# A change to a kernel

A Trainium2 kernel in raw Bass. Each change is traced through the code before it is run; then its result is given, and at the end why.

## The inputs

The reference program's inputs, by name, type and shape:

~~~text
dense_ctx: float32 [2048, 16]
ids: int32 [2048, 32]
tbl_0: float32 [125000, 32]
tbl_1: float32 [1000, 32]
tbl_2: float32 [1000, 32]
tbl_3: float32 [12500, 32]
tbl_4: float32 [1000, 32]
tbl_5: float32 [1000, 32]
tbl_6: float32 [1250, 32]
tbl_7: float32 [1250, 32]
tbl_8: float32 [1250, 32]
tbl_9: float32 [125000, 32]
tbl_10: float32 [12500, 32]
tbl_11: float32 [125000, 32]
tbl_12: float32 [12500, 32]
tbl_13: float32 [12500, 32]
tbl_14: float32 [1250, 32]
tbl_15: float32 [1250, 32]
tbl_16: float32 [1000, 32]
tbl_17: float32 [125000, 32]
tbl_18: float32 [125000, 32]
tbl_19: float32 [12500, 32]
tbl_20: float32 [1250, 32]
tbl_21: float32 [1250, 32]
tbl_22: float32 [1000, 32]
tbl_23: float32 [1250, 32]
tbl_24: float32 [125000, 32]
tbl_25: float32 [125000, 32]
tbl_26: float32 [12500, 32]
tbl_27: float32 [1250, 32]
tbl_28: float32 [1000, 32]
tbl_29: float32 [1250, 32]
tbl_30: float32 [1000, 32]
tbl_31: float32 [1000, 32]
W_top1: float32 [145, 512]
b_top1: float32 [512]
W_top2: float32 [512, 256]
b_top2: float32 [256]
W_top3: float32 [256, 1]
L0_rec_W0: float32 [128, 1024]
L0_rec_b0: float32 [128]
L0_rec_W1: float32 [128, 2048]
L0_rec_b1: float32 [128]
L0_rec_W2: float32 [1, 2048]
L0_rec_b2: float32 [1]
~~~

## The kernel

This version passes the check below. Parts that the changes do not touch are left out, as marked.

~~~python
import concourse.bass as bass
from concourse import mybir
from contextlib import ExitStack
def build(nc, dense_ctx, ids, tables, W_top1, b_top1, W_top2, b_top2, W_top3,
          W0, b0, W1, b1, W2, b2, out):
    f32 = mybir.dt.float32
    f32r = mybir.dt.float32r
    i32 = mybir.dt.int32
    ALU = mybir.AluOpType
    ACT = mybir.ActivationFunctionType
    AX = mybir.AxisListType
    BATCH, F = ids.shape
    D = tables[0].shape[1]
    ND = dense_ctx.shape[1]
    O = W0.shape[0]
    H = O // 2
    P = 128
    NBLK = BATCH // P
    DS = 8
    SPB = D // DS
    NSUP = NBLK * SPB
# ... lines 22 to 49 stand in the diff
            return ctx.enter_context(nc.sbuf_tensor(name, shape, dt))
        def ps(name, shape):
            return ctx.enter_context(nc.psum_tensor(name, shape, f32))
        def sem(name):
            return ctx.enter_context(nc.semaphore(name))
        ids_all = sb("ids_all", [P, NBLK * F], i32)
# ... lines 56 to 77 stand in the diff
        zs = sb("zs", [P, BATCH])
        zsx = sb("zsx", [64, BATCH])
        NPL, NCU = KIND.count(PLAIN), KIND.count(CUT)
# ... lines 81 to 87 stand in the diff
        wt3 = sb("wt3", [P, M2])
        b0c = sb("b0c", [P, 1])
        b1c = sb("b1c", [P, 1])
        b2c = sb("b2c", [4, 1])
        bt1 = sb("bt1", [P, M1])
# ... lines 93 to 99 stand in the diff
        w0p = stage[:, F * F + 2 * H * F:F * F + 2 * H * F + N0 * P]
        h1 = stage[:, 0:M1 * HW].rearrange("p (m c) -> p m c", m=M1)
        h2 = stage[:, M1 * HW:(M1 + M2) * HW].rearrange("p (m c) -> p m c", m=M2)
        y = stage[0:1, (M1 + M2) * HW:(M1 + M2) * HW + BATCH]
        Z0 = ps("Z0", [P, W])
        Z1 = ps("Z1", [P, W])
        TP = ps("TP", [P, 2 * HW])
        G = ps("G", [P, HW])
        S = ps("S", [P, HW])
        ids_in = sem("ids_in")
        w_in = sem("w_in")
        small_in = sem("small_in")
        const_ready = sem("const_ready")
# ... lines 113 to 122 stand in the diff
        t_done = sem("t_done")
        t_evac = sem("t_evac")
        dense_ready = sem("dense_ready")
        plain_done = sem("plain_done")
        raw_done = sem("raw_done")
        high_done = sem("high_done")
        low_done = sem("low_done")
# ... lines 130 to 136 stand in the diff
        zs_low = sem("zs_low")
        zs_high = sem("zs_high")
        g_done = sem("g_done")
        v_done = sem("v_done")
        s_done = sem("s_done")
        r_ready = sem("r_ready")
        r_free = sem("r_free")
        zs_ready = sem("zs_ready")
        top1_done = sem("top1_done")
# ... lines 146 to 151 left out
        def count(kind, n, s, last, p):
            return n * (SPB * KIND.count(kind)) + fixed(kind, s, last, p)
        def fixed(kind, s, last, p):
            l0 = KIND[N1:].count(kind)
            return 2 * l0 + s * KIND.count(kind) + KIND[:p].count(kind) \
                - (l0 if last and s == SPB - 1 else 0)
        def window(s, last, into):
            yield from ((s, p) for p in range(into, STEP if more(s, last) else N1))
            if not (last and s == SPB - 1):
                yield from ((s + 1, p) for p in range(into))
        def more(s, last):
            return not (last and s + 2 >= SPB)
        block = ctx.enter_context(nc.Block())
        @block.sync
        def _(sp):
            sp.dma_start(ids_all[:, :].rearrange("p (n f) -> p n f", f=F),
                         ids.rearrange("(n p) f -> p n f", p=P)).then_inc(ids_in, 16)
            sp.dma_start(w0s, W0).then_inc(w_in, 16)
            sp.dma_start(w1s[0:H, :], W1[H:O, :]).then_inc(w_in, 16)
            sp.dma_start(w1s[H:O, :], W1[0:H, :]).then_inc(w_in, 16)
            loads = [
                (dense_all[:, :].rearrange("p (n f) -> p n f", f=ND),
                 dense_ctx.rearrange("(n p) f -> p n f", p=P)),
                (b0c[:, :], b0.rearrange("(p a) -> p a", a=1)),
# ... lines 176 to 182 stand in the diff
                (wt3[:, :], W_top3.rearrange("(k p) a -> p (k a)", p=P)),
                (bt1[:, :], b_top1.rearrange("(k p) -> p k", p=P)),
                (bt2[:, :], b_top2.rearrange("(k p) -> p k", p=P)),
            ]
# ... lines 187 to 208 stand in the diff
            def held():
                pool.sem_inc(pool_held, 1)
            def gather(m, fields):
                held()
                for f in fields:
                    nc.gpsimd.indirect_dma_start(
                        e_gather[:, f * D:(f + 1) * D], None, tables[f],
# ... lines 216 to 221 stand in the diff
            gather(0, range(F))
            nc.gpsimd.memset(ident[:, :], 0.0).then_inc(pool_step, 1)
            pool.wait_ge(pool_step, 2)
            nc.gpsimd.affine_select(out=ident[:, :], in_=ident[:, :], compare_op=ALU.not_equal,
                                    fill=1.0, base=0, pattern=[[-1, P]], channel_multiplier=1)\
                .then_inc(const_ready, 1)
            nc.gpsimd.memset(zsx[:, :], 0.0).then_inc(const_ready, 1)
            nc.gpsimd.memset(sel4[:, :], 0.0).then_inc(pool_step, 1)
# ... lines 230 to 260 stand in the diff
            def add_direct(rows, count, slot, m, s):
                dst, src = zs[rows, bass.ds(m * P, P)], dsum[rows, slot, :]
                held()
                if s == 0:
                    nc.gpsimd.tensor_copy(dst, src).then_inc(count, 1)
                else:
                    nc.gpsimd.tensor_tensor(dst, dst, src, ALU.add).then_inc(count, 1)
                pool.wait_ge(count, m * SPB + (s + 1))
            def add_both(n, s, last):
                pool.wait_ge(summed, n * SPB + (s + 3))
                add_direct(lo, zs_low, s % 2, n, s)
                if more(s, last):
                    add_direct(hi, zs_high, s % 2, n + (s + 2) // SPB, (s + 2) % SPB)
            def add_layer2(n, s):
                rows = slice(32, 36)
                pool.wait_ge(r_ready, n * SPB + (s + 1))
                if s == 0:
                    held()
                    nc.gpsimd.tensor_copy(acc2[rows, :], r2[rows, :]).then_inc(r_free, 1)
                else:
                    nc.gpsimd.tensor_tensor(acc2[rows, :], acc2[rows, :], r2[rows, :], ALU.add)\
                        .then_inc(r_free, 1)
                pool.wait_ge(r_free, n * SPB + (1 + s + 1))
                if s == SPB - 1:
                    held()
# ... lines 286 to 299 stand in the diff
                        gather(n + 2, SPREAD[s])
                    add_both(n, s, last)
                    add_layer2(n, s)
                return at
            for g in range(2):
                pool.wait_ge(summed, g + 1)
                add_direct(hi, zs_high, g, 0, g)
            with pool.Fori(0, NBLK - 2) as n:
                one_block(n, n * BLOCK + BEGUN, True, True, False)
            at = one_block(NBLK - 2, (NBLK - 2) * BLOCK + BEGUN, True, False, False)
            one_block(NBLK - 1, at, False, False, True)
        @block.scalar
# ... lines 312 to 337 stand in the diff
                nc.scalar.activation(direct[H:O, :], Z0[H:O, :], ACT.Relu,
                                     bias=b0c[H:O, :]).then_inc(d0_ready, 1)
            def high_part(n_before, fix):
                act.wait_ge(raw_done, n_before + (fix + 1))
                act.wait_ge(used[CUT], n_before + (fix + 1))
                nc.scalar.activation(high[:, fix % RING[CUT], :], raw[:, fix % NRAW, :], ACT.Copy)\
                    .then_inc(high_done, 1)
            def high_parts(n, last, tiles):
                for s, p in tiles:
                    if KIND[p] == CUT:
# ... lines 348 to 359 stand in the diff
                evac_z0(g, g, (g + 1) * l0[KIND[-1]], 1 if g else None)
            high_parts(0, False, [(0, p) for p in range(HI_IN)])
            def one_block(n, last):
                for s in range(SPB):
                    g = n * SPB + s
                    tiles = list(window(s, last, HI_IN))
                    lead = HI_IN - PE_IN
                    for p in range(PE_IN, N1):
# ... lines 368 to 377 stand in the diff
                                count(KIND[N1 - 1], n, s, last, N1) + RING[KIND[N1 - 1]])
# ... lines 379 to 386 stand in the diff
                                n * SPB + (s + 2))
                        tiles = tiles[-lead:]
                    high_parts(n, last, tiles)
                    act.wait_ge(s_done, g + 1)
                    act.wait_ge(r_free, g + 1)
                    nc.scalar.activation(r2[32:36, :], S[0:4, 0:QW], ACT.Relu,
                                         bias=b2c[:, :]).then_inc(r_ready, 1)
            with act.Fori(0, NBLK - 1) as n:
                one_block(n, False)
            one_block(NBLK - 1, True)
            with act.Fori(0, BATCH // HW) as c:
                for m in range(M1):
                    act.wait_ge(top1_done, c * M1 + (m + 1))
                    src = (Z0, Z1)[m // 2][:, m % 2 * HW:(m % 2 + 1) * HW]
                    nc.scalar.activation(h1[:, m, :], src, ACT.Relu, bias=bt1[:, m:m + 1])\
                        .then_inc(h1_ready, 1)
                for m in range(M2):
                    act.wait_ge(top2_done, c * M2 + (m + 1))
                    nc.scalar.activation(h2[:, m, :], TP[:, m * HW:(m + 1) * HW], ACT.Relu,
                                         bias=bt2[:, m:m + 1]).then_inc(h2_ready, 1)
                act.wait_ge(top3_done, c + 1)
                nc.scalar.activation(y[:, bass.ds(c * HW, HW)], G[0:1, :], ACT.Copy).then_inc(y_ready, 1)
# ... lines 409 to 483 stand in the diff
                        .then_inc(plain_done, 1)
                    low_part()
                else:
# ... lines 487 to 498 stand in the diff
                                        AX.X, ALU.add).then_inc(summed, 1)
            def tiles_of(n, last, tiles):
# ... lines 501 to 516 stand in the diff
            low_part()
            def one_block(n, last):
                for s in range(SPB):
                    tiles_of(n, last, window(s, last, DVE_IN))
                    low_part()
                    dve.wait_ge(g_done, n * SPB + (s + 1))
                    nc.vector.tensor_tensor(v2[:, :], G[:, 0:QW], xq[:, s, :], ALU.mult)\
                        .then_inc(v_done, 1)
                    dve.wait_ge(d1_ready, n * SPB + (s + 1))
                    if more(s, last):
                        dve.wait_ge(d0_ready, n * SPB + (s + 3))
                        dve.wait_ge(zs_high, n * SPB + (s + 1))
                        sum_direct(slice(0, O), s % 2)
                    else:
                        dve.wait_ge(zs_low, n * SPB + (s - 1))
                        sum_direct(slice(0, H), s % 2)
            with dve.Fori(0, NBLK - 1) as n:
                one_block(n, False)
            one_block(NBLK - 1, True)
        @block.tensor
# ... lines 537 to 544 stand in the diff
            last.then_inc(w_turned, 1)
            for t in range(N1):
                bank = (Z1, TP)[t // 8]
                last = nc.tensor.transpose(bank[:, t % 8 * O:(t % 8 + 1) * O], w1p[:, t * P:(t + 1) * P],
# ... lines 549 to 570 stand in the diff
                kind = KIND[p]
                w = KIND[:p].count(kind)
# ... lines 573 to 578 stand in the diff
                    if done is not None:
                        pe.wait_ge(done, n_before + (fix + 1))
                    for b in range(2):
                        cols = slice(b * HW, (b + 1) * HW)
                        last = nc.tensor.matmul(Z[:, cols], wt[:, w, :], features[:, slot, cols],
# ... lines 584 to 596 stand in the diff
                for t in range(N0):
                    kind = KIND[N1 + t]
# ... lines 599 to 608 stand in the diff
                    pe.wait_ge(z1h_ready, n * SPB + (s + 1))
                if p == N1:
                    pe.wait_ge(d0_ready, n * SPB + (s + 2))
                tile(n * (SPB * KIND.count(KIND[p])), fixed(KIND[p], s, last, p), p)
            for p in range(PE_IN):
                tile_of(0, 0, False, p)
            def one_block(n, last):
                for s in range(SPB):
                    after = (s, N1 + 1) if more(s, last) else (s + 1, 1)
                    for here, p in window(s, last, PE_IN):
                        tile_of(n, here, last, p)
# ... lines 620 to 626 stand in the diff
                    if last and s == SPB - 1:
                        layer2_products(n, s)
                    pe.wait_ge(v_done, n * SPB + (s + 1))
                    nc.tensor.matmul(S[0:4, 0:QW], sel4[:, :], v2[:, :], start=True, stop=True)\
                        .then_inc(s_done, 1)
            with pe.Fori(0, NBLK - 1) as n:
                one_block(n, False)
            one_block(NBLK - 1, True)
            pe.wait_ge(zs_ready, NBLK)
            pe.wait_ge(zs_low, NSUP)
            pe.wait_ge(zs_high, NSUP)
            pe.wait_ge(dense_ready, NBLK)
            pe.wait_ge(z1h_ready, NSUP + 1)
            with pe.Fori(0, BATCH // HW) as c:
                for m in range(M1):
                    dst = (Z0, Z1)[m // 2][:, m % 2 * HW:(m % 2 + 1) * HW]
                    nc.tensor.matmul(dst, wt1a[:, m * P:(m + 1) * P], zs[:, bass.ds(c * HW, HW)],
                                     start=True, stop=False)
                    nc.tensor.matmul(dst, wt1b[:, m * P:(m + 1) * P], zsx[:, bass.ds(c * HW, HW)],
                                     start=False, stop=True).then_inc(top1_done, 1)
                for k in range(M1):
                    pe.wait_ge(h1_ready, c * M1 + (k + 1))
                    for m in range(M2):
                        last = nc.tensor.matmul(TP[:, m * HW:(m + 1) * HW], wt2[:, k, m * P:(m + 1) * P],
# ... lines 651 to 653 left out
                for k in range(M2):
                    pe.wait_ge(h2_ready, c * M2 + (k + 1))
                    last = nc.tensor.matmul(G[0:1, :], wt3[:, k:k + 1], h2[:, k, :],
                                            start=(k == 0), stop=(k == M2 - 1))
                last.then_inc(top3_done, 1)
_INS = (["dense_ctx", "ids"] + [f"tbl_{f}" for f in range(32)]
        + ["W_top1", "b_top1", "W_top2", "b_top2", "W_top3"]
        + [f"L0_rec_{w}" for w in ("W0", "b0", "W1", "b1", "W2", "b2")])
def kernel(**inputs):
# ... lines 663 to 668 left out
    for name in _INS:
        a = _np.ascontiguousarray(inputs[name])
        arrays[f"in_{name}"] = a
        aps[name] = nc.dram_tensor(f"in_{name}", a.shape, _mybir.dt.from_np(a.dtype), kind="ExternalInput").ap()
    batch = inputs["ids"].shape[0]
    out = nc.dram_tensor("out_y", (batch, 1), _mybir.dt.float32, kind="ExternalOutput").ap()
# ... lines 675 to 678 left out
~~~

## The check

Each version is built for the chip and then run in the instruction-level simulator with its race detector on. The run must end, and the outputs must be finite and agree with the reference within bounds. A version can fail by a data race, a semaphore race, a deadlock, NaN or inf, wrong values, a read of memory that it has not written, or a refusal by the build. The simulator fills memory that was never written with NaN and refuses most reads of bytes that still belong to an earlier tile.

## Change 1, to the kernel above

~~~diff
--- before.py
+++ after.py
@@ -22,28 +22,43 @@
     W = DS * P
     HW = W // 2
     QW = W // 4
-    NA, NC, NBJ = F // 8, F // 16, H // 16
+    OFF = (0, 0, F // 2, F // 2)
+    FAR = (3, 7, 11, 15)
+    NX, NH = 4, 4
+    TURN = 4
     T1, T2 = W_top1.shape[1], W_top2.shape[1]
     M1, M2 = T1 // P, T2 // P
-    ARR = [("v", 0, 1), ("v", 2, 3), ("u", 1, 3), ("v", 1, 3)] + [("u", i, i) for i in range(NA)]
-    NS = len(ARR) - NA
-    L0 = [(2, 3), (NS, 0), (NS, 1), (NS + 1, 1), (NS + 2, 1)]
-    L1 = [(i, j) for i in range(NA) for j in range(NBJ)]
+    L1 = [(i, t) for i in range(NX) for t in range(NH)]
+    L0 = [0, None, 1, 2, 3]
     N0, N1 = len(L0), len(L1)
     STEP = N1 + N0
     PLAIN, CUT = 0, 1
-    KIND = [CUT if p % 2 else PLAIN for p in range(N1)] + [PLAIN, PLAIN, CUT, PLAIN, PLAIN]
+    CUTS = (1, 4, 7, 10, 13)
+    FOLD = N1 + L0.index(None)
+    KIND = [CUT if p in CUTS or p == FOLD else PLAIN for p in range(STEP)]
     RING = [3, 3]
     NRAW = 2
     assert all(SPB * KIND.count(k) % RING[k] == 0 for k in (PLAIN, CUT))
     assert SPB * KIND.count(CUT) % NRAW == 0
-    GRP = 1 + 2 * len(ARR) + 1
-    assert GRP % 2 == 0
+    GRP = 2
     PE_IN, DVE_IN, HI_IN = 5, 7, 7
-    AFTER = {PE_IN: [0]} | {PE_IN + 1 + i: [1 + 2 * i, 2 + 2 * i] for i in range(len(ARR))}
-    AFTER[max(AFTER) + 1] = [GRP - 1]
-    assert max(AFTER) < N1
-    ROT = 2 * (NBJ - 1)
+    AFTER = {PE_IN: [0], PE_IN + 1: [1]}
+    def runs(n, f):
+        start = 0
+        for p in range(1, n + 1):
+            if p == n or any(b != a + 1 for a, b in zip(f(p - 1), f(p))):
+                yield start, p - start
+                start = p
+    def x_row(i, p):
+        b, r = divmod(p, 32)
+        return (r + OFF[b] + (FAR[b] if i is None else i)) % F
+    def PIECES(t):
+        k = TURN * t
+        return [(0, k, P - 16), (P - 16, P - 16 + k, 16 - k), (P - k, 0, k)]
+    NPIECES = 3 * (NH - 1)
+    NARR = 1 + 3 + sum(1 for i in L0 if i is not None for b in range(4) for _ in
+                       runs(32, lambda r: (x_row(i, 32 * b + r), x_row(None, 32 * b + r)))) \
+        + sum(1 for i, t in L1 for _ in runs(P, lambda p: (x_row(i, p), (p + TURN * t) % H)))
     ctx = ExitStack()
     with ctx:
         def sb(name, shape, dt=f32):
@@ -56,22 +71,20 @@
         ids_cur = sb("ids_cur", [P, F], i32)
         dense_all = sb("dense_all", [P, NBLK * ND])
         e_gather = sb("e_gather", [P, F * D])
-        e_work = sb("e_work", [P, 2 * F * D], f32r)
-        dense_work = sb("dense_work", [P, ND])
-        x2 = sb("x2", [P, HW], f32r)
-        sel = sb("sel", [P, len(ARR), P], f32r)
-        sel_q = sb("sel_q", [P, 2, P], f32r)
-        xs = sb("xs", [P, NS, W])
-        xa = sb("xa", [P, 2, NA, W])
+        e_work = sb("e_work", [P, D, P])
+        dense_work = sb("dense_work", [P, 32])
+        xs = sb("xs", [P, 2, NX, W])
+        y_arr = sb("y_arr", [P, W])
+        xm = sb("xm", [P, W])
         xq = sb("xq", [P, 4, QW])
-        hb = sb("hb", [P, 2, NBJ, W])
+        hs = sb("hs", [P, 2, NH, W])
         plain = sb("plain", [P, RING[PLAIN], W])
         raw = sb("raw", [P, NRAW, W])
         high = sb("high", [P, RING[CUT], W], f32r)
         low = sb("low", [P, RING[CUT], W], f32r)
         direct = sb("direct", [P, W])
         dsum = sb("dsum", [P, 2, P])
-        z1h = sb("z1h", [P, W])
+        z1h = sb("z1h", [P, HW])
         v2 = sb("v2", [P, QW])
         r2 = sb("r2", [P, QW])
         acc2 = sb("acc2", [P, QW])
@@ -81,7 +94,7 @@
         w_plain = sb("w_plain", [P, NPL, O])
         w_high = sb("w_high", [P, NCU, O], f32r)
         w_low = sb("w_low", [P, NCU, O], f32r)
-        w2t = sb("w2t", [P, F])
+        w2q = sb("w2q", [P, 2, P])
         wt1a = sb("wt1a", [P, T1])
         wt1b = sb("wt1b", [64, T1])
         wt2 = sb("wt2", [P, M1, T2])
@@ -93,7 +106,7 @@
         bt2 = sb("bt2", [P, M2])
         ident = sb("ident", [P, P])
         sel4 = sb("sel4", [P, 4])
-        stage = hb[:, :, :, :].rearrange("p a b c -> p (a b c)")
+        stage = hs[:, :, :, :].rearrange("p a b c -> p (a b c)")
         w0s = stage[:, 0:F * F]
         w1s = stage[:, F * F:F * F + H * F]
         w1p = stage[:, F * F + H * F:F * F + 2 * H * F]
@@ -113,10 +126,9 @@
         pool_step = sem("pool_step")
         gathered = sem("gathered")
         pool_held = sem("pool_held")
-        pe_held = sem("pe_held")
+        sp_held = sem("sp_held")
         e_ready = sem("e_ready")
         w_arranged = sem("w_arranged")
-        sel_ready = sem("sel_ready")
         w_turned = sem("w_turned")
         w_cut = sem("w_cut")
         w_ready = sem("w_ready")
@@ -130,7 +142,9 @@
         used = [sem("plain_used"), sem("cut_used")]
         h_ready = sem("h_ready")
         d0_ready = sem("d0_ready")
-        b_rot = [sem("b_rot0"), sem("b_rot1")]
+        y_in = sem("y_in")
+        x_in = [None] + [sem(f"x_in{i}") for i in range(1, NX)]
+        h_in = [sem("h_in0"), sem("h_in1")]
         z1h_ready = sem("z1h_ready")
         d1_ready = sem("d1_ready")
         summed = sem("summed")
@@ -176,7 +190,6 @@
                 (b1c[0:H, :], b1[H:O].rearrange("(p a) -> p a", a=1)),
                 (b1c[H:O, :], b1[0:H].rearrange("(p a) -> p a", a=1)),
                 (b2c[:, :], b2.rearrange("(p a) -> p a", a=1).to_broadcast([4, 1])),
-                (w2t[H:O, :], W2.rearrange("a (h m) -> (a h) m", m=F)),
                 (wt1a[0:H, :], W_top1[H:2 * H, :]),
                 (wt1a[H:O, :], W_top1[0:H, :]),
                 (wt2[:, :, :], W_top2.rearrange("(k p) n -> p k n", p=P)),
@@ -187,22 +200,66 @@
             for dst, src in loads:
                 sp.dma_start(dst, src, allow_slow_non_contiguous=dst.shape[-1] < 8)\
                     .then_inc(small_in, 16)
-            sp.wait_ge(const_ready, 1)
+            sp.wait_ge(const_ready, 3)
+            w2v = W2.rearrange("a (h m) -> (a h) m", m=F)
+            for q in range(4):
+                half, c = divmod(q, 2)
+                for at, n in runs(F, lambda r: (x_row(0, 32 * q + r),)):
+                    m = x_row(0, 32 * q + at)
+                    sp.dma_start(w2q[half * H:(half + 1) * H, c, 32 * q + at:32 * q + at + n],
+                                 w2v[:, m:m + n]).then_inc(small_in, 16)
             sp.dma_start(wt1b[0:ND, :], W_top1[2 * H + 1:2 * H + 1 + ND, :]).then_inc(small_in, 16)
             sp.dma_start(wt1b[32:36, :], W_top1[2 * H:2 * H + 1, :].to_broadcast([4, T1])).then_inc(small_in, 16)
-            with sp.Fori(0, NSUP // 2) as pair:
-                for slot in range(2):
-                    sp.wait_ge(h_ready, pair * 4 + (2 * slot + 2))
-                    for j in range(1, NBJ):
-                        sp.dma_start(hb[0:P - 16 * j, slot, j, :], hb[16 * j:P, slot, 0, :])\
-                            .then_inc(b_rot[slot], 16)
-                        sp.dma_start(hb[P - 16 * j:P, slot, j, :], hb[0:16 * j, slot, 0, :])\
-                            .then_inc(b_rot[slot], 16)
+            def wait(semaphore, value):
+                sp.wait_ge(semaphore, value)
+                sp.sem_inc(sp_held, 1)
+            def spread_x(slot, m, y_used, x_used):
+                x0 = xs[:, slot, 0, :]
+                wait(t_evac, m * GRP + GRP)
+                y_used()
+                for b in range(4):
+                    src = 64 * (b // 2) + FAR[b]
+                    sp.dma_start(y_arr[32 * b:32 * b + 32, :], x0[src:src + 32, :]).then_inc(y_in, 16)
+                for half in range(2):
+                    sp.dma_start(xm[64 * half:64 * half + 64, :], x0[64 - 64 * half:128 - 64 * half, :])\
+                        .then_inc(y_in, 16)
+                for i in range(1, NX):
+                    x_used(i)
+                    for b in range(4):
+                        src = 64 * (b // 2) + i
+                        sp.dma_start(xs[32 * b:32 * b + 32, slot, i, :], x0[src:src + 32, :])\
+                            .then_inc(x_in[i], 16)
+            def spread_h(slot, m):
+                wait(h_ready, m * 2 + 2)
+                for t in range(1, NH):
+                    for dst, src, n in PIECES(t):
+                        sp.dma_start(hs[dst:dst + n, slot, t, :], hs[src:src + n, slot, 0, :])\
+                            .then_inc(h_in[slot], 16)
+            for m in range(2):
+                def y_used():
+                    if m:
+                        sp.wait_ge(plain_done, KIND[N1:].count(PLAIN))
+                        sp.wait_ge(raw_done, KIND[N1:].count(CUT))
+                spread_x(m, m, y_used, lambda i: None)
+                spread_h(m, m)
+            def one_block(n, last):
+                for s in range(SPB):
+                    if not more(s, last):
+                        continue
+                    def products(p):
+                        wait(plain_done, count(PLAIN, n, s, last, p))
+                        wait(raw_done, count(CUT, n, s, last, p))
+                    spread_x(s % 2, n * SPB + (s + 2), lambda: products(0),
+                             lambda i: products(NH * (i + 1)))
+                    spread_h(s % 2, n * SPB + (s + 2))
+            with sp.Fori(0, NBLK - 1) as n:
+                one_block(n, False)
+            one_block(NBLK - 1, True)
             sp.wait_ge(y_ready, BATCH // HW)
             sp.dma_start(out.rearrange("b a -> a b"), y).then_inc(y_out, 16)
             sp.wait_ge(y_out, 16)
-        NSMALL = 14 * 16
-        READY = SPB + 1
+        NSMALL = (13 + 6) * 16
+        READY = 4
         @block.gpsimd
         def _(pool):
             pool.sem_inc(r_free, 1)
@@ -216,6 +273,8 @@
                         bass.IndirectOffsetOnAxis(ids_cur[:, f:f + 1], 0)).then_inc(gathered, 16)
                 pool.wait_ge(gathered, m * (16 * F) + 16 * (fields[-1] + 1))
             nc.gpsimd.memset(wt1b[:, :], 0.0).then_inc(const_ready, 1)
+            nc.gpsimd.memset(w2q[:, :, :], 0.0).then_inc(const_ready, 1)
+            nc.gpsimd.memset(dense_work[:, :], 0.0).then_inc(const_ready, 1)
             pool.wait_ge(ids_in, 16)
             nc.gpsimd.tensor_copy(ids_cur[:, :], ids_all[:, 0:F]).then_inc(pool_step, 1)
             pool.wait_ge(pool_step, 1)
@@ -230,31 +289,26 @@
             pool.wait_ge(pool_step, 3)
             for q in range(4):
                 nc.gpsimd.memset(sel4[32 * q:32 * q + 32, q:q + 1], 1.0).then_inc(const_ready, 1)
-            eg = e_gather[:, :].rearrange("p (f s h e) -> p s h e f", s=SPB, h=2, e=4)
-            ew = e_work[:, :].rearrange("p (s e h t f) -> p s h e t f", s=SPB, h=2, e=4, t=2)
-            def split(m, at):
-                for sup in range(SPB):
-                    nc.gpsimd.tensor_copy(ew[:, sup, :, :, 0, :], eg[:, sup, :, :, :])\
-                        .then_inc(pool_step, 1)
-                at += SPB
-                pool.wait_ge(pool_step, at)
-                for sup in range(SPB):
-                    nc.gpsimd.tensor_tensor(ew[:, sup, :, :, 1, :], eg[:, sup, :, :, :],
-                                            ew[:, sup, :, :, 0, :].bitcast(f32), ALU.subtract)\
-                        .then_inc(e_ready, 1)
-                nc.gpsimd.tensor_copy(dense_work[:, :], dense_all[:, bass.ds(m * ND, ND)])\
+            eg = e_gather[:, :].rearrange("p (f d) -> p d f", d=D)
+            def arrange(m):
+                for half, first, to in ((0, 0, 0), (1, F // 2, 0), (1, 0, F // 2)):
+                    n = F - first if half == 0 else F // 2
+                    dst = e_work[:, :, 64 * half:64 * half + 64].rearrange("p d (b r) -> p d b r", b=2)
+                    src = eg[:, :, first:first + n].unsqueeze(2).to_broadcast([P, D, 2, n])
+                    nc.gpsimd.tensor_copy(dst[:, :, :, to:to + n], src).then_inc(e_ready, 1)
+                nc.gpsimd.tensor_copy(dense_work[:, 0:ND], dense_all[:, bass.ds(m * ND, ND)])\
                     .then_inc(e_ready, 1)
                 pool.wait_ge(e_ready, m * READY + READY)
-                return at
             def fetch_ids(m, at):
                 nc.gpsimd.tensor_copy(ids_cur[:, :], ids_all[:, bass.ds(m * F, F)])\
                     .then_inc(pool_step, 1)
                 at += 1
                 pool.wait_ge(pool_step, at)
                 return at
-            pool.wait_ge(const_ready, 7)
+            pool.wait_ge(const_ready, 9)
             pool.wait_ge(small_in, NSMALL)
-            at = fetch_ids(1, split(0, 3))
+            arrange(0)
+            at = fetch_ids(1, 3)
             gather(1, range(F))
             BEGUN = at
             lo, hi = slice(0, H), slice(H, O)
@@ -286,14 +340,14 @@
                     nc.gpsimd.tensor_tensor(zsx[rows, bass.ds(n * P, P)], acc2[rows, 0:P],
                                             acc2[rows, P:2 * P], ALU.add).then_inc(zs_ready, 1)
                     pool.wait_ge(zs_ready, n + 1)
-            BLOCK = SPB + 1
+            BLOCK = 1
             SPREAD = {1: range(0, 8), 2: range(8, 20), 3: range(20, F)}
             def one_block(n, at, copy, fetch, last):
                 for s in range(SPB):
                     if s == 1 and copy:
-                        pool.wait_ge(t_done, n * (SPB * GRP) + ((SPB - 1) * GRP + 1))
+                        pool.wait_ge(t_done, n * (SPB * GRP) + SPB * GRP)
                         held()
-                        at = split(n + 1, at)
+                        arrange(n + 1)
                     if s == 1 and fetch:
                         at = fetch_ids(n + 2, at)
                     if fetch and s in SPREAD:
@@ -312,26 +366,20 @@
         def _(act):
             def evac_t(slot, q, gi, n_dense):
                 act.wait_ge(t_done, gi + (q + 1))
-                src = TP[:, q % 2 * HW:(q % 2 + 1) * HW]
-                a, second = divmod(q - 1, 2)
-                half = slice(second * HW, (second + 1) * HW)
-                if q == 0:
-                    dst = x2[:, :]
-                elif q < 1 + 2 * NS:
-                    dst = xs[:, a, half]
-                elif q < GRP - 1:
-                    dst = xa[:, slot % 2, a - NS, half]
-                else:
-                    dst = xq[:, slot % 4, :]
-                    if n_dense is not None:
-                        nc.scalar.activation(zsx[0:ND, bass.ds(n_dense * P, P)],
-                                             src[0:ND, QW:QW + P], ACT.Copy).then_inc(dense_ready, 1)
-                    src = src[:, 0:QW]
-                nc.scalar.activation(dst, src, ACT.Copy).then_inc(t_evac, 1)
+                if q == 0 and n_dense is not None:
+                    nc.scalar.activation(zsx[0:ND, bass.ds(n_dense * P, P)],
+                                         S[32:32 + ND, QW:QW + P], ACT.Copy).then_inc(dense_ready, 1)
+                for c in range(2):
+                    rows = slice(32 * (2 * q + c), 32 * (2 * q + c) + 32)
+                    nc.scalar.activation(xq[rows, slot, :],
+                                         TP[rows, q * HW + c * QW:q * HW + (c + 1) * QW], ACT.Copy)
+                half = slice(q * HW, (q + 1) * HW)
+                nc.scalar.activation(xs[:, slot % 2, 0, half], TP[:, half], ACT.Copy)\
+                    .then_inc(t_evac, 1)
             def evac_z0(slot, g, tiles, sums):
                 act.wait_ge(used[KIND[-1]], tiles + RING[KIND[-1]])
                 for part in range(2):
-                    nc.scalar.activation(hb[part * H:(part + 1) * H, slot, 0, :], Z0[0:H, :], ACT.Relu,
+                    nc.scalar.activation(hs[part * H:(part + 1) * H, slot, 0, :], Z0[0:H, :], ACT.Relu,
                                          bias=b0c[0:H, :]).then_inc(h_ready, 1)
                 if sums is not None:
                     act.wait_ge(summed, sums)
@@ -348,12 +396,10 @@
                         high_part(n * (SPB * KIND.count(CUT)), fixed(CUT, s, last, p))
             act.sem_inc(z1h_ready, 1)
             act.wait_ge(small_in, NSMALL)
-            act.wait_ge(const_ready, 7)
+            act.wait_ge(const_ready, 9)
             l0 = [KIND[N1:].count(k) for k in (PLAIN, CUT)]
             for g in range(2):
                 for q in range(GRP):
-                    if g and q == 1:
-                        act.wait_ge(plain_done, l0[PLAIN])
                     evac_t(g, q, g * GRP, 0 if g == 0 else None)
                 for c in range(l0[CUT]):
                     high_part(0, g * l0[CUT] + c)
@@ -368,10 +414,9 @@
                         if tiles and (more(s, last) or p + lead < N1):
                             high_parts(n, last, [tiles.pop(0)])
                         for q in AFTER.get(p, []) if more(s, last) else []:
-                            i, second = divmod(q - 1 - 2 * NS, 2)
-                            if 0 <= i < NA and second == 0:
+                            if q == 0:
                                 for kind, done in ((PLAIN, plain_done), (CUT, raw_done)):
-                                    act.wait_ge(done, count(kind, n, s, last, NBJ * (i + 1)))
+                                    act.wait_ge(done, count(kind, n, s, last, NH))
                             evac_t((s + 2) % 4, q, n * (SPB * GRP) + (s + 2) * GRP,
                                    n + 1 if s + 2 == SPB else None)
                     act.wait_ge(used[KIND[N1 - 1]],
@@ -379,8 +424,11 @@
                     act.wait_ge(summed, n * SPB + (s + 2))
                     nc.scalar.activation(direct[0:H, :], Z1[0:H, :], ACT.Relu,
                                          bias=b1c[0:H, :]).then_inc(d1_ready, 1)
-                    nc.scalar.activation(z1h[H:O, :], Z1[H:O, :], ACT.Relu,
-                                         bias=b1c[H:O, :]).then_inc(z1h_ready, 1)
+                    for half in range(2):
+                        last_half = nc.scalar.activation(
+                            z1h[half * H:(half + 1) * H, :], Z1[H:O, half * HW:(half + 1) * HW],
+                            ACT.Relu, bias=b1c[H:O, :])
+                    last_half.then_inc(z1h_ready, 1)
                     high_parts(n, last, tiles[:-lead] if more(s, last) else [])
                     if more(s, last):
                         evac_z0(s % 2, n * SPB + (s + 2), count(KIND[-1], n, s, last, STEP),
@@ -409,75 +457,63 @@
         @block.vector
         def _(dve):
             dve.wait_ge(w_in, 3 * 16)
-            w0v = w0s.rearrange("o (a b) -> o a b", b=F)
-            for t, (ua, va) in enumerate(L0):
-                dst = w0p[:, t * P:(t + 1) * P].rearrange("o (u h v) -> o u h v", h=2, v=8)
-                for h in range(2):
-                    a, b = 8 * ARR[ua][1 + h], 8 * ARR[va][1 + h]
-                    one = w0v[:, a:a + 8, b:b + 8]
-                    other = w0v[:, b:b + 8, a:a + 8].rearrange("o v u -> o u v")
+            narranged = 0
+            nc.vector.memset(w0p, 0.0).then_inc(w_arranged, 1)
+            dve.wait_ge(w_arranged, 1)
+            narranged += 1
+            def diagonal(w, a, b, n):
+                at = a * F + b
+                return w[:, at:at + (F + 1) * (n - 1) + 1:F + 1]
+            for t, i in enumerate(L0):
+                if i is None:
+                    pieces = [(32 * b, F // 2, 0, F // 2) for b in range(3)]
+                else:
+                    pieces = [(p, n, x_row(i, p), x_row(None, p)) for b in range(4) for p, n in
+                              ((32 * b + p, n) for p, n in
+                               runs(32, lambda r: (x_row(i, 32 * b + r), x_row(None, 32 * b + r))))]
+                for p, n, a, b in pieces:
+                    dst = w0p[:, t * P + p:t * P + p + n]
                     if a == b:
-                        nc.vector.tensor_copy(dst[:, :, h, :], one).then_inc(w_arranged, 1)
+                        nc.vector.tensor_copy(dst, diagonal(w0s, a, b, n)).then_inc(w_arranged, 1)
                     else:
-                        nc.vector.tensor_tensor(dst[:, :, h, :], one, other, ALU.add)\
-                            .then_inc(w_arranged, 1)
-            w1v = w1s.rearrange("o (h v i r k) -> o h i r k v", v=16, i=NA, r=2, k=4)
-            w1pv = w1p.rearrange("o (i j r k v) -> o j i r k v", i=NA, j=NBJ, r=2, k=4)
-            for j in range(NBJ):
-                for k in range(4):
-                    nc.vector.tensor_copy(w1pv[:, j, :, :, k, :], w1v[:, (k + j) % 4, :, :, k, :])\
+                        nc.vector.tensor_tensor(dst, diagonal(w0s, a, b, n), diagonal(w0s, b, a, n),
+                                                ALU.add).then_inc(w_arranged, 1)
+            for tile, (i, t) in enumerate(L1):
+                for p, n in runs(P, lambda p: (x_row(i, p), (p + TURN * t) % H)):
+                    nc.vector.tensor_copy(w1p[:, tile * P + p:tile * P + p + n],
+                                          diagonal(w1s, (p + TURN * t) % H, x_row(i, p), n))\
                         .then_inc(w_arranged, 1)
-            nc.vector.memset(sel_q[:, :, :].rearrange("p a b -> p (a b)").bitcast(f32), 0.0)\
-                .then_inc(sel_ready, 1)
-            dve.wait_ge(const_ready, 7)
-            dve.wait_ge(sel_ready, 1)
-            for r in range(4):
-                rows, half = slice(32 * r, 32 * r + 32), r // 2
-                square = ident[rows, rows]
-                for a, (kind, *blocks) in enumerate(ARR):
-                    dst = sel[rows, a, :].rearrange("p (u h v) -> p u h v", h=2, v=8)
-                    for h in range(2):
-                        ones = ident[rows, 32 * r + 8 * blocks[h]:32 * r + 8 * blocks[h] + 8]
-                        ones = ones.unsqueeze(2 if kind == "u" else 1).to_broadcast([32, 8, 8])
-                        nc.vector.tensor_copy(dst[:, :, h, :], ones).then_inc(sel_ready, 1)
-                for k in range(2):
-                    q = 2 * half + k
-                    nc.vector.tensor_copy(sel_q[rows, k, 32 * q:32 * q + 32], square)\
-                        .then_inc(sel_ready, 1)
             dve.wait_ge(w_turned, 2)
-            whole, parts = [], []
-            for z in (Z1, TP):
-                pairs = z[:, :].rearrange("p (t two o) -> p two t o", two=2, o=O)
-                whole.append(pairs[:, PLAIN, :, :])
-                parts.append(pairs[:, CUT, :, :])
-            for t in range(N0):
-                (whole, parts)[KIND[N1 + t]].append(
-                    Z0[:, t * O:(t + 1) * O].rearrange("p (t o) -> p t o", t=1))
-            at = 0
-            for src in whole:
-                nc.vector.tensor_copy(w_plain[:, at:at + src.shape[1], :], src).then_inc(w_ready, 1)
-                at += src.shape[1]
-            at = 0
-            for src in parts:
-                here = slice(at, at + src.shape[1])
-                nc.vector.tensor_copy(w_high[:, here, :], src).then_inc(w_cut, 1)
-                at += src.shape[1]
-            dve.wait_ge(w_cut, len(parts))
-            at = 0
-            for src in parts:
-                here = slice(at, at + src.shape[1])
-                nc.vector.tensor_tensor(w_low[:, here, :], src, w_high[:, here, :].bitcast(f32),
+            turned = [(Z1, TP)[p // 8][:, p % 8 * O:(p % 8 + 1) * O] for p in range(N1)] \
+                + [Z0[:, t * O:(t + 1) * O] for t in range(N0)]
+            at = [0, 0]
+            parts = []
+            for kind, src in zip(KIND, turned):
+                if kind == PLAIN:
+                    nc.vector.tensor_copy(w_plain[:, at[PLAIN], :], src).then_inc(w_ready, 1)
+                else:
+                    nc.vector.tensor_copy(w_high[:, at[CUT], :], src).then_inc(w_cut, 1)
+                    parts.append(src)
+                at[kind] += 1
+            dve.wait_ge(w_cut, NCU)
+            for k, src in enumerate(parts):
+                nc.vector.tensor_tensor(w_low[:, k, :], src, w_high[:, k, :].bitcast(f32),
                                         ALU.subtract).then_inc(w_ready, 1)
-                at += src.shape[1]
+            dve.wait_ge(w_ready, NPL + NCU)
+            fold = KIND[:FOLD].count(CUT)
+            nc.vector.tensor_copy(w_high[32:64, fold, :], w_low[32:64, fold, :].bitcast(f32))\
+                .then_inc(w_ready, 1)
             waiting = []
             def low_part():
-                for n_before, fix in waiting:
+                for n_before, fix, fold in waiting:
                     dve.wait_ge(high_done, n_before + (fix + 1))
-                    nc.vector.tensor_tensor(low[:, fix % RING[CUT], :], raw[:, fix % NRAW, :],
-                                            high[:, fix % RING[CUT], :].bitcast(f32), ALU.subtract)\
-                        .then_inc(low_done, 1)
+                    rows = slice(64, P) if fold else slice(0, P)
+                    part = high[rows, fix % RING[CUT], :]
+                    dst = part if fold else low[:, fix % RING[CUT], :]
+                    nc.vector.tensor_tensor(dst, raw[rows, fix % NRAW, :], part.bitcast(f32),
+                                            ALU.subtract).then_inc(low_done, 1)
                 waiting.clear()
-            def product(kind, n_before, fix, in0, in1):
+            def product(kind, n_before, fix, in0, in1, fold=False):
                 if kind == PLAIN:
                     dve.wait_ge(used[PLAIN], n_before + (fix + 1))
                     nc.vector.tensor_tensor(plain[:, fix % RING[PLAIN], :], in0, in1, ALU.mult)\
@@ -487,12 +523,15 @@
                     nc.vector.tensor_tensor(raw[:, fix % NRAW, :], in0, in1, ALU.mult)\
                         .then_inc(raw_done, 1)
                     low_part()
-                    waiting.append((n_before, fix))
-            def layer0(slot, t, n_before, fix, groups):
-                def rows(a):
-                    return xs[:, a, :] if a < NS else xa[:, slot, a - NS, :]
-                dve.wait_ge(t_evac, groups + 1 + 2 * (max(L0[t]) + 1))
-                product(KIND[N1 + t], n_before, fix, rows(L0[t][0]), rows(L0[t][1]))
+                    waiting.append((n_before, fix, fold))
+            def layer0(slot, t, n_before, fix, m):
+                i = L0[t]
+                if t == 0:
+                    dve.wait_ge(y_in, m * (16 * 6) + 16 * 6)
+                elif i is not None:
+                    dve.wait_ge(x_in[i], m * (16 * 4) + 16 * 4)
+                product(KIND[N1 + t], n_before, fix, xs[:, slot, i or 0, :],
+                        xm[:, :] if i is None else y_arr[:, :], i is None)
             def sum_direct(rows, slot):
                 nc.vector.tensor_reduce(dsum[rows, slot, :],
                                         direct[rows, :].rearrange("p (d b) -> p b d", b=P),
@@ -501,16 +540,17 @@
                 for s, p in tiles:
                     n_before, fix = n * (SPB * KIND.count(KIND[p])), fixed(KIND[p], s, last, p)
                     if p >= N1:
-                        layer0(s % 2, p - N1, n_before, fix, n * (SPB * GRP) + (s + 2) * GRP)
+                        layer0(s % 2, p - N1, n_before, fix, n * SPB + (s + 2))
                         continue
                     if p == 0:
-                        dve.wait_ge(b_rot[s % 2], n * (16 * ROT * SPB // 2) + 16 * ROT * (s // 2 + 1))
-                    i, j = L1[p]
-                    product(KIND[p], n_before, fix, xa[:, s % 2, i, :], hb[:, s % 2, j, :])
+                        per = 16 * NPIECES
+                        dve.wait_ge(h_in[s % 2], n * (per * SPB // 2) + per * (s // 2 + 1))
+                    i, t = L1[p]
+                    product(KIND[p], n_before, fix, xs[:, s % 2, i, :], hs[:, s % 2, t, :])
             for g in range(2):
                 for t in range(N0):
                     kind = KIND[N1 + t]
-                    layer0(g, t, 0, g * KIND[N1:].count(kind) + KIND[N1:N1 + t].count(kind), g * GRP)
+                    layer0(g, t, 0, g * KIND[N1:].count(kind) + KIND[N1:N1 + t].count(kind), g)
                 dve.wait_ge(d0_ready, g + 1)
                 sum_direct(slice(H, O), g)
             tiles_of(0, False, [(0, p) for p in range(DVE_IN)])
@@ -537,8 +577,8 @@
         def _(pe):
             for kind in (PLAIN, CUT):
                 pe.sem_inc(used[kind], RING[kind])
-            pe.wait_ge(const_ready, 7)
-            pe.wait_ge(w_arranged, 2 * N0 + 4 * NBJ)
+            pe.wait_ge(const_ready, 9)
+            pe.wait_ge(w_arranged, NARR)
             for t in range(N0):
                 last = nc.tensor.transpose(Z0[:, t * O:(t + 1) * O], w0p[:, t * P:(t + 1) * P],
                                            ident[:, :])
@@ -549,22 +589,12 @@
                                            ident[:, :])
             last.then_inc(w_turned, 1)
             def turn(s, q):
-                bank = TP[:, q % 2 * HW:(q % 2 + 1) * HW]
-                if q == 0:
-                    for e in range(4):
-                        cols = slice((s * 4 + e) * P, (s * 4 + e + 1) * P)
-                        last = nc.tensor.transpose(bank[:, e * P:(e + 1) * P],
-                                                   e_work[:, cols].bitcast(f32), ident[:, :])
-                elif q < GRP - 1:
-                    k, half = divmod(q - 1, 2)
-                    rows = slice(64 * half, 64 * half + 64)
-                    last = nc.tensor.matmul(bank, sel[rows, k, :], x2[rows, :], start=True, stop=True)
-                else:
-                    if s == 0:
-                        nc.tensor.transpose(bank[0:ND, QW:QW + P], dense_work[:, :], ident[:, :])
-                    for k in range(2):
-                        last = nc.tensor.matmul(bank[:, 0:QW], sel_q[:, k, :], x2[:, k * QW:(k + 1) * QW],
-                                                start=(k == 0), stop=(k == 1))
+                if s == 0 and q == 0:
+                    nc.tensor.matmul(S[32:64, QW:QW + P], dense_work[:, :], ident[:, :],
+                                     start=True, stop=True)
+                for e in range(4):
+                    last = nc.tensor.transpose(TP[:, q * HW + e * P:q * HW + (e + 1) * P],
+                                               e_work[:, DS * s + 4 * q + e, :], ident[:, :])
                 last.then_inc(t_done, 1)
             def tile(n_before, fix, p):
                 Z, first, end = (Z1, 0, N1) if p < N1 else (Z0, N1, STEP)
@@ -573,6 +603,8 @@
                 slot = fix % RING[kind]
                 if kind == PLAIN:
                     passes = [(w_plain, plain, plain_done)]
+                elif p == FOLD:
+                    passes = [(w_high, high, low_done)]
                 else:
                     passes = [(w_high, high, high_done), (w_low, high, None), (w_high, low, low_done)]
                 for k, (wt, features, done) in enumerate(passes):
@@ -584,13 +616,12 @@
                                                 start=(p == first and k == 0),
                                                 stop=(p == end - 1 and k == len(passes) - 1))
                 last.then_inc(used[kind], 1)
-            pe.wait_ge(w_ready, 2 + 2 + N0)
-            pe.wait_ge(sel_ready, 1 + 4 * (2 * len(ARR) + 2))
+            pe.wait_ge(w_ready, NPL + NCU + 1)
             pe.wait_ge(e_ready, READY)
             for g in range(2):
                 for q in range(GRP):
-                    if g * GRP + q:
-                        pe.wait_ge(t_evac, g * GRP + max(q - 1, 1 if q else 0))
+                    if g:
+                        pe.wait_ge(t_evac, q + 1)
                     turn(g, q)
                 if g:
                     pe.wait_ge(d0_ready, g)
@@ -599,10 +630,9 @@
                     tile(0, g * KIND[N1:].count(kind) + KIND[N1:N1 + t].count(kind), N1 + t)
             def layer2_products(n, s):
                 pe.wait_ge(z1h_ready, n * SPB + (s + 2))
-                pe.sem_inc(pe_held, 1)
-                for q in range(4):
-                    last = nc.tensor.matmul(G[32 * q:32 * q + 32, 0:QW], w2t[H:O, :],
-                                            z1h[H:O, q * QW:(q + 1) * QW], start=True, stop=True)
+                for c in range(2):
+                    last = nc.tensor.matmul(G[:, 0:QW], w2q[:, c, :], z1h[:, c * QW:(c + 1) * QW],
+                                            start=(c == 0), stop=(c == 1))
                 last.then_inc(g_done, 1)
             def tile_of(n, s, last, p):
                 if p == 0:
@@ -620,7 +650,7 @@
                         for q in AFTER.get(p, []) if here == s and more(s, last) else []:
                             if q == 0 and s + 2 == SPB:
                                 pe.wait_ge(e_ready, n * READY + 2 * READY)
-                            pe.wait_ge(t_evac, n * (SPB * GRP) + (s + 2) * GRP + (1 if q == 1 else q - 1))
+                            pe.wait_ge(t_evac, n * (SPB * GRP) + (s + 1) * GRP + (q + 1))
                             turn((s + 2) % SPB, q)
                         if (here, p) == after:
                             layer2_products(n, s)
~~~

### Trace

**Step 1. Inventory of the hunks.**
- Constants: OFF, FAR, NX, NH, TURN, L0 with a `None` tile, KIND, GRP=2, AFTER, `runs`, `x_row`, `PIECES`, NARR.
- SBUF: e_work, dense_work, xs, y_arr, xm, hs, z1h and w2q change; x2, sel, sel_q, xa and w2t go.
- Semaphores: sp_held, y_in, x_in and h_in arrive; pe_held, sel_ready and b_rot go.
- SP: w2q loads, `spread_x`, `spread_h`.
- Pool: three memsets, `arrange`, BLOCK=1, t_done wait.
- ACT: `evac_t`, two-part z1h.
- DVE: weight arrangement, fold tile, layer0 waits.
- PE: direct transposes, dense matmul in S, fold pass, layer 2 through w2q.

Sizes follow from the code: P=128, F=32, W=1024, HW=512, QW=256, H=64, O=128, SPB=4 (SPREAD and the slots), so D=32; N1=16, N0=5.

**Step 2. KIND and rings.** CUTS gives 5 and FOLD=17 gives one more: NCU=6, NPL=15. 60%3=0, 24%3=0, 24%2=0, so the asserts hold. `w0p` ends at 1024+4096+640=5760 of the 8192 columns of `stage`.

**Step 3. Do e_work and x_row agree?** Half 0 gets f=r twice; half 1 gets f=16..31 at r=0..15 and f=0..15 at r=16..31. That is (r+OFF[b])%32. The three copies plus dense make 4 increments, which is READY.

**Step 4. Do the DMAs build the rows the weights expect?** y_arr for b=3 reads 64+15=79..110 and gives f=(r+31)%32; x_row gives r+16+15. For xs[i], b=1, rows i..i+31 give r+i. xm swaps halves. PIECES(3): (0,12,112), (112,124,4), (116,0,12).

Correction to that last one: the third piece starts at P-k=116, and the second covers 112..115, so the rows 0..127 are covered once, all equal to (p+12)%128. No read passes row 127.

**Step 5. Is every pair covered once?** L1: (h-f) mod 32 = 4t-i-OFF; 4t-i spans -3..12, and OFF adds 0 or 16, giving all 32; b parity gives both halves of 64. L0: FAR[b]-i spans 0..15. Distance 16 is the fold, r=0..15. `diagonal` indexes a*F+b with step F+1, and `runs` cuts at each wrap. Equal indices are copied, others summed both ways. The DVE increments are 1 memset, 3 fold pieces, then the same `runs`: NARR exactly. The memset is waited for by `dve.wait_ge(w_arranged, 1)`.

**Step 6. Fold tile.** w_high[32:64] becomes w_low, and `high[64:128]` is overwritten by raw-high. One pass then sums Wh·xh (rows 0..15), Wl·xh (32..47), Wh·xl (64..79); the other weight rows are zero. Rows 0, 32 and 64 all hold x_r·x_{r+16} in raw. w_ready totals 15+6+1, and PE waits for `NPL + NCU + 1`. PE waits for low_done, which follows the wait on high_done. Both inputs of the in-place subtract start at partition 64.

**Step 7. Can the fold stall PE?** PE at 17 needs low_done. DVE goes to 18, 19, 20, then (s+1,0), which needs 18 consumed. If the low part came only with the next cut tile, this would be a cycle. The plain branch, however, keeps `.then_inc(plain_done, 1)` followed by `low_part()`. So the low part follows tile 18, which needs only tile 14 used and x_in[1]. No cycle.

**Step 8. SP waits, prelude.** m=0: t_evac≥2, y_in reaches 96, x_in[i] 64, then h_ready≥2, which needs L0 of group 0 alone. m=1: t_evac≥4; y_used waits plain_done≥4 and raw_done≥1, so group 0 has read y_arr and xm. PE turns group 1 after t_evac≥q+1. All advance.

**Step 9. SP waits, middle trip n=1, s=0, m=6.** t_evac≥14 comes from ACT after PE tiles 5 and 6. `products(0)` covers L0 of group 5, the last reader of y_arr. x_in[i] writes wait for products of p<4(i+1), the readers of xs[0,i]. x_in[3] waits for p<16, while DVE needs it only at t=4. h_ready≥14 comes after used for all L0 of group 6, hence after the DVE reads of hs slot 0. DVE waits y_in≥6·96+96, and SP adds nothing to y_in for m=7 before DVE has passed. h_in: 9 DMAs make 144; slot 0, n=1, s=0 needs 288+144=432, the third use. Final trips with `more` false issue nothing, and DVE wants nothing beyond NSUP groups.

**Step 10. xs slot 0 rewritten by ACT.** ACT waits for counts at p=NH=4, the last L1 reader with i=0. The DMA readers finished before DVE passed y_in and x_in, and those passes precede these counts. DVE lost its t_evac wait; SP's `wait(t_evac, ...)` before the y_in DMAs closes that.

**Step 11. TP and e_work.** For m=6, q=1, PE waits t_evac≥8+2+2=12, the evacuation of (5,1). Pool waits t_done≥n·8+8 at s=1; group 3 is turned in PE stage 1 at p=5,6, and nothing there needs Pool's stage-1 adds: ACT's r_free and DVE's zs_high were met by stage 0. PE's e_ready≥4n+8 matches arrange(n+1). pool_step goes 3, 4, then one per block.

**Step 12. Small loads.** The list holds 11 after w2t leaves, plus 2 for wt1b: 13. w2q: q=0,1 one run each, q=2,3 two each, 6. const_ready is 3+1+1+4=9. SP's wait at 3 is met by the three first Pool memsets, in Pool's order.

**Step 13. Layer 2.** z1h row-half h, columns c·QW, is quarter q=2h+c of Z1. Column block q of w2q is nonzero only there, so G[32q..] is quarter q. xq rows take the same quarter. Zeros come from the memset before the DMA. z1h is free because s_done of the previous stage was waited. Only the second z1h activation increments, but the Trainium skill's PSUM page says ScalarE's queue is strict FIFO. v_done guards G. PE sees w2q through ACT's small_in wait.

**Step 14. S shared by dense and layer 2.** PE writes S[32:64, 256:384] at s=2 while ACT may still read S[0:4] of stage 1; no wait orders them. Is this a bank collision? The skill's PSUM page puts the conflict at bank × 32-partition quadrant, and different quadrants run clean. These are quadrants 1 and 0. Start likewise clears only quadrant 1. dense_work columns ND..31 are zeroed. The reverse pair is ordered by z1h_ready, g_done and v_done.

**Step 15. Space.** Changed arrays fall from about 84 KB to about 74 KB per partition. PSUM remains 8 banks.

**Step 16. Weighing.** No fault was followed to a failure. The riskiest access is the dense matmul into S beside ACT's read, closed by the output rows `S[32:64, ...]` lying in another quadrant. Next is the in-place fold, closed by the `low_part()` in the plain branch. Residual risk lies in a bank-wide conflict check or in unprinted lines. The forecast is a pass.

Verdict before the run: it passes the check (chance of passing: 80 in 100).

### Result

The version passed the check.

## Why change 1 passed

A near version failed with a data race:

~~~text
PsumBankConflict: PSUM bank conflict (core 0): Activation READ(S) and the earlier PE WRITE(S) both use PSUM bank 7, partitions 0-31, and nothing orders them: the earlier instruction is PE instruction #225 and engine Activation is only synchronized with PE instructions through #222.
Prior Instruction I-2926 :  PE Matmult wait:S[t_evac]>=R[PE_tmp_2923] out=[dt.float32@S_set+256:[[512, 16], [1, 128]]] in=[dt.float32@ident_set:[[128, 128], [1, 128]], dt.float32@dense_work_set:[[16, 128], [1, 16]]] start_tensor_calc=True stop_tensor_calc=True is_transpose=True tile_size=(128, 32) tile_position=(0, 0) 
[cut]
~~~

From that version to this one (the hunks that bear on the fault; 4 others are left out):

~~~diff
--- before.py
+++ after.py
@@ -73,5 +73,5 @@
         e_gather = sb("e_gather", [P, F * D])
         e_work = sb("e_work", [P, D, P])
-        dense_work = sb("dense_work", [P, ND])
+        dense_work = sb("dense_work", [P, 32])
         xs = sb("xs", [P, 2, NX, W])
         y_arr = sb("y_arr", [P, W])
@@ -275,4 +275,5 @@
             nc.gpsimd.memset(wt1b[:, :], 0.0).then_inc(const_ready, 1)
             nc.gpsimd.memset(w2q[:, :, :], 0.0).then_inc(const_ready, 1)
+            nc.gpsimd.memset(dense_work[:, :], 0.0).then_inc(const_ready, 1)
             pool.wait_ge(ids_in, 16)
             nc.gpsimd.tensor_copy(ids_cur[:, :], ids_all[:, 0:F]).then_inc(pool_step, 1)
@@ -296,5 +297,5 @@
                     src = eg[:, :, first:first + n].unsqueeze(2).to_broadcast([P, D, 2, n])
                     nc.gpsimd.tensor_copy(dst[:, :, :, to:to + n], src).then_inc(e_ready, 1)
-                nc.gpsimd.tensor_copy(dense_work[:, :], dense_all[:, bass.ds(m * ND, ND)])\
+                nc.gpsimd.tensor_copy(dense_work[:, 0:ND], dense_all[:, bass.ds(m * ND, ND)])\
                     .then_inc(e_ready, 1)
                 pool.wait_ge(e_ready, m * READY + READY)
@@ -368,5 +369,5 @@
                 if q == 0 and n_dense is not None:
                     nc.scalar.activation(zsx[0:ND, bass.ds(n_dense * P, P)],
-                                         S[0:ND, QW:QW + P], ACT.Copy).then_inc(dense_ready, 1)
+                                         S[32:32 + ND, QW:QW + P], ACT.Copy).then_inc(dense_ready, 1)
                 for c in range(2):
                     rows = slice(32 * (2 * q + c), 32 * (2 * q + c) + 32)
@@ -590,5 +591,6 @@
             def turn(s, q):
                 if s == 0 and q == 0:
-                    nc.tensor.transpose(S[0:ND, QW:QW + P], dense_work[:, :], ident[:, :])
+                    nc.tensor.matmul(S[32:64, QW:QW + P], dense_work[:, :], ident[:, :],
+                                     start=True, stop=True)
                 for e in range(4):
                     last = nc.tensor.transpose(TP[:, q * HW + e * P:q * HW + (e + 1) * P],
~~~

The easiest break was the new use of `S` for the dense columns. The original kernel turned them into a `TP` half; this version writes them to `S`, the bank that layer 2 uses. PE turns group `s + 2` at `p == PE_IN` behind a `t_evac` wait. In ACT's order, the earlier evacuation that satisfies this wait precedes its `S[0:4, 0:QW]` read, so the wait does not cover that read.

The near version wrote `S[0:ND, QW:QW + P]`, with ND 16 by the message's `[512, 16]`. The checker reported an ACT read and a PE write in "PSUM bank 7, partitions 0-31", with ACT synchronized only through PE #222 and the write at #225. The message does not print the ACT instruction, but it is the `S[0:4, 0:QW]` read: ACT's only other read of `S`, the dense one, waits for the `t_done` of that same turn. Disjoint columns did not help.

The passing version writes `S[32:64, QW:QW + P]` and reads `S[32:32 + ND, QW:QW + P]`. The rule, from the Trainium skill's PSUM page and matching the message's partition range, is that a collision needs the same bank and the same 32-partition quadrant. `start=True` likewise clears written-bits only in the quadrant written. The 32-wide `dense_work` is zeroed by its memset, and the copy fills only `0:ND`, so the matmul reads no unwritten column.

On a chip. No chip run of this version is shown, and a pass in the simulator leaves that open.

The trace in hindsight. The forecast was right. Step 14 decided it: it found the unordered pair in `S` and closed it by quadrant, which the near version's failure confirms.

Step 15 holds for the arrays that change size. `hb` and `hs` are equally large, 32768 bytes per partition; without them, and with the weight arrays, the total goes from 84160 to 74368 bytes per partition. Step 1 miscounts: the change adds two Pool memsets, `w2q` and `dense_work`, since the one of `wt1b` was there before.

Step 13 closes the first `z1h` activation, which has no increment, by "strict FIFO". That is queue order, and the page does not state completion order for ScalarE; the pass settles this for the checker only.

Step 16's doubt about a bank-wide conflict check is settled: the check accepts separate quadrants. Step 12's count of 11 is right: the kernel and the diff together print every entry of `loads`.

To carry over. When a small result is moved into a PSUM bank that another engine reads, compare the 32-partition quadrants of every unordered pair, not their columns. If the output is widened to fill its own quadrant, check that the added operand columns are written first.
